# A change to a kernel

A Trainium2 kernel in raw Bass. Each change is traced through the code before it is run; then its result is given, and at the end why.

## The inputs

From the reference program:

~~~python
kernel_name = 'mk_cond_seq_d2_seqx_r2_f8a922'
~~~

The reference program's inputs, by name, type and shape:

~~~text
x: float32 [2, 2048, 512]
cond_256: float32 [2, 128]
L0_cond_norm_w: float32 [512, 128]
L0_cond_up_w: float32 [4096, 512]
L0_cond_down_w: float32 [512, 2048]
L1_cond_Wd: float32 [128, 512]
L1_cond_bd: float32 [128]
L1_cond_Wu: float32 [512, 128]
L1_cond_bu: float32 [512]
L1_cond_Wdd: float32 [65536, 128]
L1_cond_bdd: float32 [65536]
L1_cond_Wdu: float32 [65536, 128]
L1_cond_bdu: float32 [65536]
~~~

## The kernel

This version passes the check below.

~~~python
from contextlib import ExitStack
import numpy as np
import concourse.bass as bass
from concourse import mybir
from concourse.alu_op_type import AluOpType as ALU
F32 = mybir.dt.float32
F16 = mybir.dt.float16
F8 = mybir.dt.float8e4
I32 = mybir.dt.int32
ACT = mybir.ActivationFunctionType
AX_X = mybir.AxisListType.X
AR = bass.bass_isa.ReduceOp
P = 128
B, S, D = 2, 2048, 512
FF = 2048
H = 128
BN = 128
TB = 512
WIDTHS = [TB] * (B * S // TB - 1) + [TB // 2] * 2
NB = len(WIDTHS)
FIRST = [sum(WIDTHS[:i]) for i in range(NB)]
BATCH = [t // S for t in FIRST]
KD = D // P
NP = FF // P
UW = 2 * P
QG = 4
EPS_RMS = 1e-6
EPS_QUANT = 1e-5
DELTA_SCALE = 0.1
ROUND = 1.5 * 2.0 ** 23
EXP_MASK = 0x7F800000
RSQRT_SEED = 0x5F3759DF
NEWTON = 3
U_EXP, X_EXP = 14, 9
NG_HALF = BN * D // (4 * 512)
NG = 2 * NG_HALF
STEPS = NB * NP
EARLY = 2
DW_FIRST, DW_LAST = 4, 82
ASSEMBLE = DW_LAST + 1
def groups_of_step(p):
    if not DW_FIRST <= p <= DW_LAST:
        return range(0)
    def before(q):
        q -= q % NP == NP - 1
        return EARLY + max(q - DW_FIRST, 0) * (NG - EARLY) // (DW_LAST + 1 - DW_FIRST)
    return range(before(p), before(p + 1))
PARKED = (0, 1, 2)
ADAPTER_STEP = {3: ASSEMBLE + 2, 0: 5 * NP + 12, 4: 6 * NP + 2, 5: 7 * NP + 2, 6: 8 * NP + 2}
BACK_STEP = {0: 5 * NP + 9, 2: 7 * NP + 6, 1: 8 * NP + 6}
TAIL = (2, 7), (1, 8)
ADAPTERS = list(ADAPTER_STEP) + list(TAIL[0] + TAIL[1])
TENANTS = [[("x", 0), ("x", 4), ("x", 8)],
           [("x", 1), ("x", 5), ("back", 2)],
           [("x", 2), ("x", 6), ("back", 1)],
           [("x", 3), ("back", 0), ("x", 7)]]
FIRST_IN = [1, 0, 0, 0]
def seat(kind, i):
    return next((slot, t.index((kind, i))) for slot, t in enumerate(TENANTS) if (kind, i) in t)
SQUARES = 8
GROUP_MAX = (3, 7, 14)
STAT_PAIR = 12
def aux_plan():
    def adapter(n):
        return [("mid", n)] + [("up", n, k) for k in range(KD)]
    uses = [("scale", 0), ("stat", 0), ("dw", 0), ("rs", 0), ("dw", 1)]
    for p in range(STEPS):
        i, j = divmod(p, NP)
        uses += [("dw", g) for g in groups_of_step(p)]
        if j == STAT_PAIR and i + 1 < NB:
            uses.append(("stat", i + 1))
        for n, step in ADAPTER_STEP.items():
            if p == step:
                uses += adapter(n)
        if j == NP - 2 and i + 1 < NB:
            uses.append(("rs", i + 1))
        if j == NP - 1 and i > 0:
            uses += [("y", i - 1, k) for k in range(KD)]
    for two in TAIL:
        uses += [("mid", n) for n in two] + [("up", n, k) for n in two for k in range(KD)]
    return {key: n for n, key in enumerate(uses)}
def build(nc, x, cond, norm_w, up_w, down_w, Wd, bd, Wu, bu, Wdd, bdd, Wdu, bdu, out):
    aux = aux_plan()
    aux_keys = list(aux)
    with ExitStack() as ctx:
        def sb(name, shape, dt=F32):
            return ctx.enter_context(nc.sbuf_tensor(name, shape, dt))
        def sem(name):
            return ctx.enter_context(nc.semaphore(name))
        u_hi = sb("u_hi", [P, NP, KD, UW], F16)
        u_lo = sb("u_lo", [P, NP, KD, UW], F16)
        wq = sb("wq", [P, NP, D], F8)
        x_sb = sb("x_sb", [P, 4, KD, TB])
        x_hi = sb("x_hi", [P, KD, TB], F16)
        x_lo = sb("x_lo", [P, KD, TB], F16)
        h_sb = sb("h_sb", [P, NP, TB])
        q_sb = sb("q_sb", [P, NP, TB], F16)
        w_ring = sb("w_ring", [P, 4, 1024])
        gelu = sb("gelu", [P, 2, TB])
        tmp = sb("tmp", [P, 2, TB])
        work = sb("work", [P, TB])
        stage = sb("stage", [P, 2, TB])
        l1_wd = sb("l1_wd", [P, B, KD, BN])
        l1_wu = sb("l1_wu", [P, B, D])
        yscale = sb("yscale", [P, TB])
        hmax = sb("hmax", [P, TB])
        hstep = sb("hstep", [P, TB])
        qscale = sb("qscale", [P, TB])
        ident = sb("ident", [P, P])
        ones = sb("ones", [P, 1])
        cond_sb = sb("cond_sb", [P, 32])
        bd_sb = sb("bd_sb", [P, 1])
        bu_sb = sb("bu_sb", [P, KD])
        cs = sb("cs", [P, KD, B])
        cs_max = sb("cs_max", [P, B])
        cs_all = sb("cs_all", [P, B])
        cs_pow = sb("cs_pow", [P, B])
        cs_mul = sb("cs_mul", [P, B])
        cs_x = sb("cs_x", [P, KD, B])
        um = sb("um", [P, NP])
        um_all = sb("um_all", [P, NP])
        um_pow = sb("um_pow", [P, NP])
        um_mul = sb("um_mul", [P, NP])
        unscale = sb("unscale", [P, B, NP])
        dabs = sb("dabs", [P, 8])
        dsum = sb("dsum", [P, 1])
        dsum_all = sb("dsum_all", [P, 1])
        wmean = sb("wmean", [P, 1])
        wmul = sb("wmul", [P, 1])
        ms = sb("ms", [P, KD])
        ms_half = sb("ms_half", [P, KD])
        rs = sb("rs", [P, 2, KD])
        rs_t = sb("rs_t", [P, KD])
        u_raw = q_sb[:, :, :].rearrange("p c t -> p (c t)").bitcast(F32).rearrange(
            "p (s k m) -> p s k m", s=4, k=KD)
        d_raw = x_sb[:, 3, :, :].rearrange("p (s c) t -> p s (c t)", s=2)
        norm_raw = stage[:, 0, :]
        up_ps = [ctx.enter_context(nc.psum_tensor(f"up_ps{n}", [P, TB], F32)) for n in range(4)]
        aux_ps = [ctx.enter_context(nc.psum_tensor(f"aux_ps{n}", [P, TB], F32)) for n in range(4)]
        def bank(*key):
            return aux_ps[aux[key] % 4]
        s_small = sem("s_small")
        s_u = [sem(f"s_u{n}") for n in range(4)]
        s_d = [sem(f"s_d{n}") for n in range(2)]
        s_w = [sem(f"s_w{n}") for n in range(4)]
        s_x = [sem(f"s_load_x{n}") for n in range(4)]
        s_x0 = [sem(f"s_load_first{k}") for k in range(KD)]
        s_move = [sem(f"s_move{n}") for n in range(2)]
        s_store = [sem(f"s_store{n}") for n in range(4)]
        s_last_store = sem("s_last_store")
        s_zero = sem("s_zero")
        s_const = sem("s_const")
        s_gate = sem("s_gate")
        s_val = sem("s_val")
        s_aux = sem("s_aux")
        s_last = sem("s_last")
        s_um = sem("s_um")
        s_uma = sem("s_uma")
        s_umul = sem("s_umul")
        s_uhi = sem("s_uhi")
        s_ulo = sem("s_ulo")
        s_table = sem("s_table")
        s_cs = sem("s_cs")
        s_cm = sem("s_cm")
        s_cma = sem("s_cma")
        s_ms = sem("s_ms")
        s_sq = sem("s_sq")
        s_sqr = sem("s_sqr")
        s_rs = sem("s_rs")
        s_xs = sem("s_xs")
        s_xhi = sem("s_xhi")
        s_xlo = sem("s_xlo")
        s_gelu = sem("s_gelu")
        s_h = sem("s_h")
        s_gm = sem("s_gm")
        s_m = sem("s_m")
        s_ma = sem("s_ma")
        s_qm = sem("s_qm")
        s_q = sem("s_q")
        s_y = sem("s_y")
        s_x1 = sem("s_x1")
        s_relu = sem("s_relu")
        s_out = sem("s_out")
        s_dabs = sem("s_dabs")
        s_dsum = sem("s_dsum")
        s_dsuma = sem("s_dsuma")
        s_wq = sem("s_wq")
        s_stage = sem("s_stage")
        s_l1w = sem("s_l1w")
        s_chain = sem("s_chain")
        def aux_ready(eng, *key):
            eng.wait_ge(s_aux, aux[key] + 1)
        def reader_done(key):
            kind, i = key[:2]
            def position(n):
                return ADAPTERS.index(n) if n in ADAPTERS else 0
            return {
                "scale": (s_cs, 1),
                "stat": (s_ms, i + 1),
                "rs": (s_xs, KD * (i + 1)),
                "dw": (s_stage, i + 1),
                "y": (s_x1, KD * i + key[-1] + 1),
                "mid": (s_relu, position(i) + 1),
                "up": (s_out, KD * position(i) + key[-1] + 1),
            }[kind]
        block = ctx.enter_context(nc.Block())
        def arrived(kind, i):
            slot, n = seat(kind, i)
            return s_x[slot], 16 * (n + 1 - FIRST_IN[slot])
        def left(kind, i):
            slot, n = seat(kind, i)
            return s_store[slot], 16 * (n + 1)
        def on_chip(kind, i):
            return x_sb[:, seat(kind, i)[0], :, 0:WIDTHS[i]]
        def in_dram(dram, i):
            return dram[:, :, FIRST[i]:FIRST[i] + WIDTHS[i]]
        @block.sync
        def _(sp):
            def load_u(j):
                if j >= 4:
                    sp.wait_ge(s_ulo, j - 3)
                sp.dma_start(u_raw[:, j % 4, :, :], up_w[j]).then_inc(s_u[j % 4], 16)
            def load_d(n):
                if 2 <= n < 10:
                    sp.wait_ge(s_dabs, n - 1)
                elif n >= 10:
                    sp.wait_ge(s_wq, n - 9)
                sp.dma_start(d_raw[:, n % 2, :], down_w[n % 8]).then_inc(s_d[n % 2], 16)
            def load_w(n):
                if n >= 4:
                    sp.wait_ge(s_aux, aux["dw", (n - 4) // 2] + 1)
                src = Wdd if n < NG else Wdu
                sp.dma_start(w_ring[:, n % 4, :], src[n % NG]).then_inc(s_w[n % 4], 16)
            def load(kind, i):
                slot, n = seat(kind, i)
                if n:
                    sp.wait_ge(*left(*TENANTS[slot][n - 1]))
                if (kind, i) == ("x", 3):
                    sp.wait_ge(s_wq, 8)
                if kind == "back":
                    sp.wait_ge(*left("x", i))
                    sp.dma_start(on_chip(kind, i), in_dram(out, i)).then_inc(s_x[slot], 16)
                else:
                    sp.dma_start(on_chip(kind, i), in_dram(x, i)).then_inc(s_x[slot], 16)
            def load_first():
                for k in range(KD):
                    sp.dma_start(on_chip("x", 0)[:, k, :], in_dram(x, 0)[:, k, :])\
                        .then_inc(s_x0[k], 16)
            def park(i):
                sp.wait_ge(s_x1, KD * (i + 1))
                sp.dma_start(in_dram(out, i), on_chip("x", i)).then_inc(left("x", i)[0], 16)
            def store(i):
                tenant = ("back" if i in PARKED else "x", i)
                sp.wait_ge(s_out, KD * (ADAPTERS.index(i) + 1))
                sp.dma_start(in_dram(out, i), on_chip(*tenant)).then_inc(left(*tenant)[0], 16)
            load_first()
            sp.dma_start(norm_raw, norm_w).then_inc(s_small, 16)
            sp.wait_ge(s_zero, 1)
            sp.dma_start(cond_sb[:, 0:B], cond).then_inc(s_small, 16)
            sp.dma_start(bd_sb[:, :], bd).then_inc(s_small, 16)
            sp.dma_start(bu_sb[:, :], bu).then_inc(s_small, 16)
            load_u(0)
            for n in range(2 * EARLY):
                load_w(n)
                if n == 1:
                    load_u(1)
            load_u(2)
            for g in groups_of_step(DW_FIRST):
                load_w(2 * g)
                load_w(2 * g + 1)
            for p in range(STEPS):
                i, j = divmod(p, NP)
                if i == 0 and j + 3 < NP:
                    load_u(j + 3)
                if i == 0 and j % 2 == 0:
                    load_d(j // 2)
                if i == 1 and j < 8:
                    load_d(8 + j)
                if p >= DW_FIRST:
                    for g in groups_of_step(p + 1):
                        load_w(2 * g)
                        load_w(2 * g + 1)
                if p == DW_LAST:
                    for n, parts in ((2 * NG, (Wd, bdd)), (2 * NG + 1, (Wu, bdu))):
                        sp.wait_ge(s_aux, aux["dw", (n - 4) // 2] + 1)
                        for c, part in enumerate(parts):
                            sp.dma_start(w_ring[:, n % 4, 512 * c:512 * c + 512], part)\
                                .then_inc(s_w[n % 4], 16)
                if j == 2 and i - 2 in PARKED:
                    park(i - 2)
                if j == 4 and i + 1 < NB:
                    load("x", i + 1)
                for n in ADAPTERS:
                    if p == ADAPTER_STEP.get(n, STEPS) + 3:
                        store(n)
                    if p == BACK_STEP.get(n):
                        load("back", n)
            for n in ADAPTERS[-4:-1]:
                store(n)
            n = ADAPTERS[-1]
            for k in range(KD):
                sp.wait_ge(s_out, KD * (NB - 1) + k + 1)
                sp.dma_start(in_dram(out, n)[:, k, :], on_chip("x", n)[:, k, :])\
                    .then_inc(s_last_store, 16)
            for slot, tenants in enumerate(TENANTS):
                if tenants[-1][1] == n:
                    sp.wait_ge(s_last_store, 16 * KD)
                else:
                    sp.wait_ge(*left(*tenants[-1]))
        @block.gpsimd
        def _(pool):
            pool.memset(ones[:, :], 1.0).then_inc(s_const, 1)
            pool.memset(ident[:, :], 1.0).then_inc(s_const, 1)
            pool.wait_ge(s_const, 2)
            pool.affine_select(out=ident[:, :], in_=ident[:, :], compare_op=ALU.is_equal, fill=0.0,
                               base=0, pattern=[[-1, P]], channel_multiplier=1).then_inc(s_const, 1)
            def all_u(j):
                pool.wait_ge(s_um, j + 1)
                pool.partition_all_reduce(um_all[:, j:j + 1], um[:, j:j + 1], P, AR.absmax)\
                    .then_inc(s_uma, 1)
            def all_h(i):
                w = WIDTHS[i]
                pool.wait_ge(s_m, i + 1)
                pool.partition_all_reduce(work[:, 0:w], hmax[:, 0:w], P, AR.absmax)\
                    .then_inc(s_ma, 1)
            pool.wait_ge(s_cm, 1)
            pool.partition_all_reduce(cs_all[:, :], cs_max[:, :], P, AR.absmax).then_inc(s_cma, 1)
            for j in range(NP):
                all_u(j)
            all_h(0)
            pool.wait_ge(s_dsum, 1)
            pool.partition_all_reduce(dsum_all[:, :], dsum[:, :], P, AR.add).then_inc(s_dsuma, 1)
            for i in range(1, NB):
                all_h(i)
        @block.scalar
        def _(act):
            def squares(i, ks):
                w = WIDTHS[i]
                for k in ks:
                    if i == 0:
                        act.wait_ge(s_x0[k], 16)
                    elif k == 0:
                        act.wait_ge(*arrived("x", i))
                    n = (KD - 1) * i + k - 1
                    if k == 0:
                        if i:
                            act.wait_ge(s_gm, 2 * (i - 1) + 1)
                        dst = work[:, 0:w]
                    else:
                        if k <= 2 and i:
                            act.wait_ge(s_xlo, KD * i)
                        if k > 2:
                            act.wait_ge(s_sqr, n - 1)
                        dst = tmp[:, k % 2, 0:w]
                    act.activation(dst, x_sb[:, i % 4, k, 0:w], ACT.Square).then_inc(s_sq, 1)
            def x_high(i):
                w = WIDTHS[i]
                if i:
                    act.wait_ge(s_val, NP * i)
                for k in range(KD):
                    act.wait_ge(s_xs, KD * i + k + 1)
                    act.activation(x_hi[:, k, 0:w], tmp[:, k % 2, 0:w], ACT.Copy)\
                        .then_inc(s_xhi, 1)
            def u_high(j):
                act.wait_ge(s_umul, 3 * j + 1)
                act.activation(u_hi[:, j, :, :], u_raw[:, j % 4, :, :], ACT.Copy,
                               scale=um_mul[:, j:j + 1]).then_inc(s_uhi, 1)
            def down_abs(n):
                act.wait_ge(s_d[n % 2], 16 * (n // 2 + 1))
                act.activation(d_raw[:, n % 2, :], d_raw[:, n % 2, :], ACT.Abs,
                               accum_out=dabs[:, n:n + 1]).then_inc(s_dabs, 1)
            def stage_group(g):
                aux_ready(act, "dw", g)
                if g >= 2:
                    act.wait_ge(s_move[g % 2], 16 * B * (g // 2))
                act.activation(stage[:, g % 2, :], bank("dw", g)[:, :], ACT.Copy)\
                    .then_inc(s_stage, 1)
                act.wait_ge(s_stage, g + 1)
                for b in range(B):
                    rows = stage[b:b + 97:32, g % 2, :]
                    if g < NG_HALF:
                        dst = l1_wd[g:g + 97:32, b, :, :].rearrange("q k n -> q (k n)")
                    else:
                        dst = l1_wu[g - NG_HALF:g - NG_HALF + 97:32, b, :]
                    act.dma_start(dst, rows).then_inc(s_move[g % 2], 16)
            def adapter_relu(n):
                a = ADAPTERS.index(n)
                aux_ready(act, "mid", n)
                if a >= 2:
                    aux_ready(act, "up", ADAPTERS[a - 2], KD - 1)
                w = WIDTHS[n]
                act.activation(stage[:, a % 2, 0:w], bank("mid", n)[:, 0:w], ACT.Relu,
                               bias=bd_sb[:, 0:1]).then_inc(s_relu, 1)
            act.wait_ge(s_const, 1)
            act.activation(ms_half[:, 0:1], ones[:, :], ACT.Gelu).then_inc(s_table, 1)
            squares(0, range(KD))
            u_high(0)
            x_high(0)
            u_high(1)
            for g in range(EARLY):
                stage_group(g)
            for p in range(STEPS):
                i, j = divmod(p, NP)
                if i == 0 and j + 2 < NP:
                    u_high(j + 2)
                act.wait_ge(s_gate, p + 1)
                if i == 0:
                    act.wait_ge(s_umul, 3 * (j + 1))
                if p >= 2:
                    act.wait_ge(s_h, p - 1)
                w = WIDTHS[i]
                act.activation(gelu[:, p % 2, 0:w], up_ps[2 * (p % 2)][:, 0:w], ACT.Gelu,
                               scale=unscale[:, BATCH[i], j:j + 1]).then_inc(s_gelu, 1)
                if i == 0 and j % 2 == 1:
                    down_abs(j // 2)
                if j > 0:
                    for g in groups_of_step(p - 1):
                        stage_group(g)
                if 0 <= j - SQUARES < KD - 1 and i + 1 < NB:
                    squares(i + 1, range(2) if j == SQUARES else (j - SQUARES + 1,))
                for n, step in ADAPTER_STEP.items():
                    if p == step + 1:
                        adapter_relu(n)
                if j == NP - 1 and i + 1 < NB:
                    x_high(i + 1)
                if j == NP - 1:
                    for g in groups_of_step(p):
                        stage_group(g)
            for n in ADAPTERS[-4:]:
                adapter_relu(n)
        @block.tensor
        def _(pe):
            def take(*key):
                n = aux[key]
                if n >= 4:
                    pe.wait_ge(*reader_done(aux_keys[n - 4]))
                return aux_ps[n % 4]
            def up_half(p, half, sem_):
                i, j = divmod(p, NP)
                ps = up_ps[2 * (p % 2) + (1 - half)]
                w = WIDTHS[i]
                cols = slice(P * half, P * half + P)
                for k in range(KD):
                    if j == 0 and half == 1:
                        pe.wait_ge(s_xhi, KD * i + k + 1)
                        pe.wait_ge(s_xlo, KD * i + k + 1)
                    whi, wlo = u_hi[:, j, k, cols], u_lo[:, j, k, cols]
                    xhi, xlo = x_hi[:, k, 0:w], x_lo[:, k, 0:w]
                    pe.matmul(ps[:, 0:w], whi, xhi, start=(k == 0), stop=False)
                    pe.matmul(ps[:, 0:w], whi, xlo, start=False, stop=False)
                    mm = pe.matmul(ps[:, 0:w], wlo, xhi, start=False, stop=(k == KD - 1))
                mm.then_inc(sem_, 1)
            def pair(p):
                if p < NP:
                    pe.wait_ge(s_uhi, p + 1)
                    pe.wait_ge(s_ulo, p + 1)
                if p >= 2:
                    pe.wait_ge(s_gelu, p - 1)
                up_half(p, 1, s_gate)
                if p >= 2:
                    pe.wait_ge(s_h, p - 1)
                up_half(p, 0, s_val)
            def adapter_group(g):
                ps = take("dw", g)
                for q in range(4):
                    n = 2 * g + q // 2
                    if q % 2 == 0:
                        pe.wait_ge(s_w[n % 4], 16 * (n // 4 + 1))
                    mm = pe.matmul(ps[32 * q:32 * q + 32, :], cond_sb[:, :],
                                   w_ring[:, n % 4, 512 * (q % 2):512 * (q % 2) + 512],
                                   start=True, stop=True)
                mm.then_inc(s_aux, 1)
            def stat(i):
                ps = take("stat", i)
                pe.wait_ge(s_sqr, (KD - 1) * (i + 1))
                for t in range(WIDTHS[i] // P):
                    mm = pe.matmul(ps[:, t:t + 1], work[:, P * t:P * t + P], ones[:, :],
                                   start=True, stop=True)
                mm.then_inc(s_aux, 1)
            def spread_rs(i):
                ps = take("rs", i)
                pe.wait_ge(s_rs, i + 1)
                for t in range(WIDTHS[i] // P):
                    mm = pe.transpose(ps[:, P * t:P * t + P],
                                      rs[:, i % 2, t:t + 1].to_broadcast([P, P]), ident[:, :])
                mm.then_inc(s_aux, 1)
            def down(i, k):
                ps = take("y", i, k)
                w = WIDTHS[i]
                if k == 0:
                    pe.wait_ge(s_q, NP * (i + 1))
                    pe.wait_ge(s_wq, 8)
                for c in range(NP):
                    mm = pe.matmul(ps[:, 0:w], wq[:, c, P * k:P * k + P], q_sb[:, c, 0:w],
                                   start=(c == 0), stop=(c == NP - 1))
                mm.then_inc(s_aux, 1)
            def last_down(i):
                w = WIDTHS[i]
                banks = up_ps
                for c in range(NP):
                    pe.wait_ge(s_q, NP * i + c + 1)
                    for k in range(KD):
                        mm = pe.matmul(banks[k][:, 0:w], wq[:, c, P * k:P * k + P],
                                       q_sb[:, c, 0:w],
                                       start=(c == 0), stop=(c == NP - 1))
                        if c == NP - 1:
                            mm.then_inc(s_last, 1)
            def adapter_mid(i):
                kind = "back" if i in PARKED else "x"
                ps = take("mid", i)
                w = WIDTHS[i]
                pe.wait_ge(s_l1w, 4)
                if kind == "back":
                    pe.wait_ge(*arrived(kind, i))
                for k in range(KD):
                    if kind == "x":
                        pe.wait_ge(s_x1, KD * i + k + 1)
                    mm = pe.matmul(ps[:, 0:w], l1_wd[:, BATCH[i], k, :], on_chip(kind, i)[:, k, :],
                                   start=(k == 0), stop=(k == KD - 1))
                mm.then_inc(s_aux, 1)
            def adapter_up(i):
                a = ADAPTERS.index(i)
                w = WIDTHS[i]
                pe.wait_ge(s_relu, a + 1)
                for k in range(KD):
                    ps = take("up", i, k)
                    pe.matmul(ps[:, 0:w], l1_wu[:, BATCH[i], P * k:P * k + P], stage[:, a % 2, 0:w],
                              start=True, stop=True).then_inc(s_aux, 1)
            pe.wait_ge(s_const, 3)
            pe.wait_ge(s_small, 64)
            ps = take("scale", 0)
            for k in range(KD):
                mm = pe.matmul(ps[:, B * k:B * k + B], norm_raw[:, P * k:P * k + P],
                               cond_sb[:, 0:B], start=True, stop=True)
            mm.then_inc(s_aux, 1)
            stat(0)
            adapter_group(0)
            spread_rs(0)
            adapter_group(1)
            for p in range(STEPS):
                i, j = divmod(p, NP)
                pair(p)
                for g in groups_of_step(p):
                    adapter_group(g)
                if j == STAT_PAIR and i + 1 < NB:
                    stat(i + 1)
                for n, step in ADAPTER_STEP.items():
                    if p == step:
                        adapter_mid(n)
                    if p == step + 1:
                        adapter_up(n)
                if j == NP - 2 and i + 1 < NB:
                    spread_rs(i + 1)
                if j == NP - 1:
                    if i > 0:
                        for k in range(KD):
                            down(i - 1, k)
            for two in TAIL:
                if two == TAIL[-1]:
                    last_down(NB - 1)
                for n in two:
                    adapter_mid(n)
                for n in two:
                    adapter_up(n)
        @block.vector
        def _(dve):
            links = [0]
            def link(ins):
                ins.then_inc(s_chain, 1)
                links[0] += 1
                dve.wait_ge(s_chain, links[0])
            def power_of_two(pow_, mul, top, exp, last):
                link(dve.tensor_scalar(mul, top, 1e-30, None, ALU.max))
                link(dve.tensor_scalar(pow_.bitcast(I32), mul.bitcast(I32), EXP_MASK, None,
                                       ALU.bitwise_and))
                ins = dve.tensor_scalar(mul.bitcast(I32), pow_.bitcast(I32), -1.0,
                                        float((254 + exp) * 2 ** 23), ALU.mult, ALU.add)
                last(ins)
            def u_max(j):
                dve.wait_ge(s_u[j % 4], 16 * (j // 4 + 1))
                dve.tensor_reduce(um[:, j:j + 1],
                                  u_raw[:, j % 4, :, :].rearrange("p k m -> p (k m)"), AX_X,
                                  ALU.max, apply_absolute_value=True).then_inc(s_um, 1)
            def u_scale(j):
                dve.wait_ge(s_uma, j + 1)
                power_of_two(um_pow[:, j:j + 1], um_mul[:, j:j + 1], um_all[:, j:j + 1], U_EXP,
                             lambda ins: ins.then_inc(s_umul, 1))
                for b in range(B):
                    dve.tensor_scalar(unscale[:, b, j:j + 1], um_pow[:, j:j + 1],
                                      2.0 ** -(U_EXP + X_EXP), cs_pow[:, b:b + 1],
                                      ALU.mult, ALU.mult).then_inc(s_umul, 1)
            def u_low(j):
                dve.wait_ge(s_uhi, j + 1)
                dve.wait_ge(s_umul, 3 * j + 1)
                flat = lambda t: t.rearrange("p k m -> p (k m)")
                dve.scalar_tensor_tensor(out=flat(u_lo[:, j, :, :]),
                                         in0=flat(u_raw[:, j % 4, :, :]),
                                         scalar=um_mul[:, j:j + 1], in1=flat(u_hi[:, j, :, :]),
                                         op0=ALU.mult, op1=ALU.subtract).then_inc(s_ulo, 1)
            def condition():
                aux_ready(dve, "scale", 0)
                ins = dve.tensor_scalar(cs[:, :, :].rearrange("p k b -> p (k b)"),
                                        bank("scale", 0)[:, 0:KD * B], 1.0, None, ALU.add)
                ins.then_inc(s_cs, 1)
                dve.wait_ge(s_cs, 1)
                dve.tensor_reduce(cs_max[:, :], cs[:, :, :].rearrange("p k b -> p b k"), AX_X,
                                  ALU.max, apply_absolute_value=True).then_inc(s_cm, 1)
            def condition_scale():
                dve.wait_ge(s_cma, 1)
                power_of_two(cs_pow[:, :], cs_mul[:, :], cs_all[:, :], X_EXP, link)
                for b in range(B):
                    link(dve.tensor_scalar(cs_x[:, :, b], cs[:, :, b], cs_mul[:, b:b + 1], None,
                                           ALU.mult))
            def add_squares(i, ks):
                for k in ks:
                    dve.wait_ge(s_sq, KD * i + k + 1)
                    n = (KD - 1) * i + k
                    if k > 1:
                        dve.wait_ge(s_sqr, n - 1)
                    w = WIDTHS[i]
                    dve.tensor_tensor(work[:, 0:w], work[:, 0:w], tmp[:, k % 2, 0:w], ALU.add)\
                        .then_inc(s_sqr, 1)
            def rsqrt(i):
                aux_ready(dve, "stat", i)
                w = WIDTHS[i] // P
                ins = dve.tensor_scalar(ms[:, 0:w], bank("stat", i)[:, 0:w], 1.0 / D, EPS_RMS,
                                        ALU.mult, ALU.add)
                ins.then_inc(s_ms, 1)
                dve.wait_ge(s_ms, i + 1)
                if i == 0:
                    dve.wait_ge(s_table, 1)
                a, half, t, y = ms[:, 0:w], ms_half[:, 0:w], rs_t[:, 0:w], rs[:, i % 2, 0:w]
                link(dve.tensor_scalar(half, a, -0.5, None, ALU.mult))
                link(dve.tensor_scalar(t.bitcast(I32), a.bitcast(I32), 1, None,
                                       ALU.logical_shift_right))
                link(dve.tensor_scalar(y.bitcast(I32), t.bitcast(I32), -1.0, float(RSQRT_SEED),
                                       ALU.mult, ALU.add))
                for n in range(NEWTON):
                    link(dve.tensor_tensor(t, y, y, ALU.mult))
                    link(dve.tensor_tensor(t, t, half, ALU.mult))
                    ins = dve.scalar_tensor_tensor(out=y, in0=t, scalar=1.5, in1=y,
                                                   op0=ALU.add, op1=ALU.mult)
                    if n < NEWTON - 1:
                        link(ins)
                ins.then_inc(s_rs, 1)
            def xs(i, k):
                w = WIDTHS[i]
                if k == 0:
                    aux_ready(dve, "rs", i)
                    dve.wait_ge(s_sqr, (KD - 1) * (i + 1))
                if k >= 2:
                    dve.wait_ge(s_xlo, KD * i + k - 1)
                dve.scalar_tensor_tensor(
                    out=tmp[:, k % 2, 0:w], in0=bank("rs", i)[:, 0:w],
                    scalar=cs_x[:, k, BATCH[i]:BATCH[i] + 1], in1=x_sb[:, i % 4, k, 0:w],
                    op0=ALU.mult, op1=ALU.mult).then_inc(s_xs, 1)
            def x_low(i, k):
                w = WIDTHS[i]
                dve.wait_ge(s_xhi, KD * i + k + 1)
                dve.wait_ge(s_xs, KD * i + k + 1)
                dve.tensor_tensor(x_lo[:, k, 0:w], tmp[:, k % 2, 0:w], x_hi[:, k, 0:w],
                                  ALU.subtract).then_inc(s_xlo, 1)
            def prepare(i):
                for k in range(KD):
                    x_low(i, k)
                    if k + 2 < KD:
                        xs(i, k + 2)
            def multiply(p):
                i, j = divmod(p, NP)
                dve.wait_ge(s_val, p + 1)
                dve.wait_ge(s_gelu, p + 1)
                if i == 0:
                    dve.wait_ge(s_umul, 3 * (j + 1))
                else:
                    dve.wait_ge(s_q, p + 1 - NP)
                w = WIDTHS[i]
                dve.scalar_tensor_tensor(out=h_sb[:, j, 0:w], in0=up_ps[2 * (p % 2) + 1][:, 0:w],
                                         scalar=unscale[:, BATCH[i], j:j + 1],
                                         in1=gelu[:, p % 2, 0:w], op0=ALU.mult, op1=ALU.mult)\
                    .then_inc(s_h, 1)
            def group_max(i, g):
                c = QG * g
                dve.wait_ge(s_h, NP * i + c + QG)
                w = WIDTHS[i]
                src = h_sb[:, c:c + QG, 0:w].rearrange("p c t -> p t c")
                if g == 0:
                    if i:
                        dve.wait_ge(s_ma, i)
                    link(dve.tensor_reduce(hmax[:, 0:w], src, AX_X, ALU.max,
                                           apply_absolute_value=True))
                    return
                if g == 2 and i + 1 < NB:
                    aux_ready(dve, "stat", i + 1)
                link(dve.tensor_reduce(work[:, 0:w], src, AX_X, ALU.max, apply_absolute_value=True))
                ins = dve.tensor_tensor(hmax[:, 0:w], hmax[:, 0:w], work[:, 0:w], ALU.max)
                if g == NP // QG - 1:
                    ins.then_inc(s_m, 1)
                else:
                    ins.then_inc(s_gm, 1)
                    dve.wait_ge(s_gm, 2 * i + g)
            def scales(i):
                w = WIDTHS[i]
                dve.wait_ge(s_ma, i + 1)
                link(dve.tensor_scalar(hstep[:, 0:w], work[:, 0:w], EPS_QUANT, 1.0 / 127.0,
                                       ALU.max, ALU.mult))
                link(dve.reciprocal(qscale[:, 0:w], hstep[:, 0:w]))
            def y_scale(i):
                w = WIDTHS[i]
                link(dve.tensor_scalar(yscale[:, 0:w], hstep[:, 0:w], wmean[:, 0:1], None, ALU.mult))
            def q_product(i, c):
                w = WIDTHS[i]
                h = h_sb[:, c, 0:w]
                dve.tensor_tensor(h, h, qscale[:, 0:w], ALU.mult).then_inc(s_qm, 1)
            def q_round(i, c):
                w = WIDTHS[i]
                if c == 0 and i:
                    aux_ready(dve, "y", i - 1, KD - 1)
                dve.wait_ge(s_qm, NP * i + c + 1)
                dve.tensor_scalar(q_sb[:, c, 0:w], h_sb[:, c, 0:w], ROUND, -ROUND, ALU.add,
                                  ALU.add).then_inc(s_q, 1)
            def residual_product(i, k):
                w = WIDTHS[i]
                if i == NB - 1:
                    dve.wait_ge(s_last, k + 1)
                    y = up_ps[k][:, 0:w]
                else:
                    aux_ready(dve, "y", i, k)
                    y = bank("y", i, k)[:, 0:w]
                dve.tensor_tensor(y, y, yscale[:, 0:w], ALU.mult).then_inc(s_y, 1)
                return y
            def residual(i, ks):
                y = residual_product(i, ks[0])
                for k in ks:
                    ahead = residual_product(i, k + 1) if k + 1 in ks else None
                    xk = on_chip("x", i)[:, k, :]
                    dve.wait_ge(s_y, KD * i + k + 1)
                    dve.tensor_tensor(xk, y, xk, ALU.add).then_inc(s_x1, 1)
                    y = ahead
            def finish(i, k):
                aux_ready(dve, "up", i, k)
                w = WIDTHS[i]
                xk = on_chip("back" if i in PARKED else "x", i)[:, k, :]
                dve.scalar_tensor_tensor(out=xk, in0=bank("up", i, k)[:, 0:w],
                                         scalar=bu_sb[:, k:k + 1], in1=xk,
                                         op0=ALU.add, op1=ALU.add).then_inc(s_out, 1)
            def down_mean():
                dve.wait_ge(s_dabs, 8)
                dve.tensor_reduce(dsum[:, :], dabs[:, :], AX_X, ALU.add).then_inc(s_dsum, 1)
            def down_scale():
                dve.wait_ge(s_dsuma, 1)
                link(dve.tensor_scalar(wmean[:, :], dsum_all[:, :], 1.0 / (D * FF), 1e-5,
                                       ALU.mult, ALU.max))
                link(dve.reciprocal(wmul[:, :], wmean[:, :]))
            def down_quantise(n):
                dve.wait_ge(s_d[n % 2], 16 * (4 + n // 2 + 1))
                raw = d_raw[:, n % 2, :]
                link(dve.tensor_scalar(raw, raw, wmul[:, 0:1], 1.0, ALU.mult, ALU.min))
                link(dve.tensor_scalar(raw, raw, -1.0, ROUND, ALU.max, ALU.add))
                dve.tensor_scalar(wq[:, 2 * n:2 * n + 2, :].rearrange("p c d -> p (c d)"), raw,
                                  ROUND, None, ALU.subtract, saturate=False).then_inc(s_wq, 1)
            def assemble():
                for n in range(2):
                    dve.wait_ge(s_move[n], 16 * B * NG // 2)
                for n, dst in ((0, l1_wd[:, :, :, :].rearrange("p b k n -> p b (k n)")),
                               (1, l1_wu[:, :, :])):
                    slot = (2 * NG + n) % 4
                    dve.wait_ge(s_w[slot], 16 * (NG // 2) + 32)
                    for b in range(B):
                        link(dve.tensor_tensor(dst[:, b, :], dst[:, b, :],
                                               w_ring[:, slot, 512:1024], ALU.add))
                        dve.scalar_tensor_tensor(out=dst[:, b, :], in0=dst[:, b, :],
                                                 scalar=DELTA_SCALE, in1=w_ring[:, slot, 0:512],
                                                 op0=ALU.mult, op1=ALU.add).then_inc(s_l1w, 1)
            dve.memset(cond_sb[:, :], 0.0).then_inc(s_zero, 1)
            add_squares(0, range(1, KD))
            condition()
            u_max(0)
            condition_scale()
            u_scale(0)
            rsqrt(0)
            u_low(0)
            xs(0, 0)
            xs(0, 1)
            prepare(0)
            u_max(1)
            u_scale(1)
            for p in range(STEPS):
                i, j = divmod(p, NP)
                if i == 0:
                    if j + 2 < NP:
                        u_max(j + 2)
                    if j + 1 < NP:
                        u_low(j + 1)
                    if j + 2 < NP:
                        u_scale(j + 2)
                if i:
                    if j == 0:
                        q_product(i - 1, 0)
                    if j + 1 < NP:
                        q_product(i - 1, j + 1)
                    q_round(i - 1, j)
                if j == NP - 1 and i + 1 < NB:
                    xs(i + 1, 0)
                    xs(i + 1, 1)
                multiply(p)
                if 1 <= j - SQUARES < KD and i + 1 < NB:
                    add_squares(i + 1, (j - SQUARES,))
                if j == STAT_PAIR + 1 and i + 1 < NB:
                    rsqrt(i + 1)
                if j in GROUP_MAX:
                    group_max(i, GROUP_MAX.index(j))
                if i == 1 and j < 8:
                    down_quantise(j)
                if p == ASSEMBLE:
                    assemble()
                for n, step in ADAPTER_STEP.items():
                    if p == step + 2:
                        for k in range(KD):
                            finish(n, k)
                if j == NP - 1:
                    if i + 1 < NB:
                        prepare(i + 1)
                    group_max(i, NP // QG - 1)
                    if i == 0:
                        down_mean()
                        scales(i)
                        down_scale()
                    else:
                        y_scale(i - 1)
                        residual(i - 1, range(0, 1))
                        scales(i)
                        residual(i - 1, range(1, KD))
            i = NB - 1
            q_product(i, 0)
            for c in range(NP):
                if c + 1 < NP:
                    q_product(i, c + 1)
                q_round(i, c)
                for a in range(2):
                    if c - 8 - 4 * a in (0, 1):
                        for k in (0, 1):
                            finish(TAIL[0][a], 2 * (c - 8 - 4 * a) + k)
            y_scale(i)
            residual(i, range(KD))
            for n in TAIL[1]:
                for k in range(KD):
                    finish(n, k)
def kernel(x, cond_256, L0_cond_norm_w, L0_cond_up_w, L0_cond_down_w, L1_cond_Wd, L1_cond_bd,
           L1_cond_Wu, L1_cond_bu, L1_cond_Wdd, L1_cond_bdd, L1_cond_Wdu, L1_cond_bdu):
    import concourse.bacc as bacc
    from concourse.bass_utils import run_bass_kernel_spmd
    lay = {
        "x": np.asarray(x).reshape(B * S, KD, P).transpose(2, 1, 0),
        "cond": np.asarray(cond_256).T,
        "norm_w": np.asarray(L0_cond_norm_w).T,
        "up_w": np.asarray(L0_cond_up_w).reshape(2, NP, P, KD, P).transpose(1, 4, 3, 0, 2)
            .reshape(NP, P, KD, UW),
        "down_w": np.asarray(L0_cond_down_w).reshape(D, NP // 2, 2, P).transpose(1, 3, 2, 0)
            .reshape(NP // 2, P, 2 * D),
        "Wd": np.asarray(L1_cond_Wd).reshape(BN, KD, P).transpose(2, 1, 0).reshape(P, KD * BN),
        "bd": np.asarray(L1_cond_bd).reshape(BN, 1),
        "Wu": np.asarray(L1_cond_Wu).T,
        "bu": np.asarray(L1_cond_bu).reshape(KD, P).T,
        "Wdd": np.asarray(L1_cond_Wdd).reshape(BN, KD, 4, NG_HALF, H).transpose(3, 4, 2, 1, 0)
            .reshape(NG_HALF, H, 2, 1024).transpose(0, 2, 1, 3).reshape(NG, H, 1024),
        "bdd": np.asarray(L1_cond_bdd).reshape(BN, KD, P).transpose(2, 1, 0).reshape(P, KD * BN),
        "Wdu": np.asarray(L1_cond_Wdu).reshape(D, 4, NG_HALF, H).transpose(2, 3, 1, 0)
            .reshape(NG_HALF, H, 2, 1024).transpose(0, 2, 1, 3).reshape(NG, H, 1024),
        "bdu": np.asarray(L1_cond_bdu).reshape(D, BN).T,
    }
    nc = bacc.Bacc("TRN2", target_bir_lowering=False, num_devices=1)
    arrays, args = {}, []
    for name, a in lay.items():
        a = np.ascontiguousarray(a)
        arrays[f"in_{name}"] = a
        args.append(nc.dram_tensor(f"in_{name}", a.shape, mybir.dt.from_np(a.dtype),
                                   kind="ExternalInput").ap())
    args.append(nc.dram_tensor("out", (P, KD, B * S), F32, kind="ExternalOutput").ap())
    build(nc, *args)
    got = run_bass_kernel_spmd(nc, [arrays], core_ids=[0]).results[0]["out"]
    return np.ascontiguousarray(got.transpose(2, 1, 0)).reshape(B, S, D)
~~~

## The check

Each version is built for the chip and then run in the instruction-level simulator with its race detector on. The run must end, and the outputs must be finite and agree with the reference within bounds. A version can fail by a data race, a semaphore race, a deadlock, NaN or inf, wrong values, a read of memory that it has not written, or a refusal by the build. The simulator fills memory that was never written with NaN and refuses most reads of bytes that still belong to an earlier tile.

## Change 1, to the kernel above

~~~diff
--- before.py
+++ after.py
@@ -36,7 +36,7 @@
 NG = 2 * NG_HALF
 STEPS = NB * NP
 EARLY = 2
-DW_FIRST, DW_LAST = 4, 82
+DW_FIRST, DW_LAST = 4, 81
 ASSEMBLE = DW_LAST + 1
 def groups_of_step(p):
     if not DW_FIRST <= p <= DW_LAST:
@@ -46,8 +46,8 @@
         return EARLY + max(q - DW_FIRST, 0) * (NG - EARLY) // (DW_LAST + 1 - DW_FIRST)
     return range(before(p), before(p + 1))
 PARKED = (0, 1, 2)
-ADAPTER_STEP = {3: ASSEMBLE + 2, 0: 5 * NP + 12, 4: 6 * NP + 2, 5: 7 * NP + 2, 6: 8 * NP + 2}
-BACK_STEP = {0: 5 * NP + 9, 2: 7 * NP + 6, 1: 8 * NP + 6}
+ADAPTER_STEP = {3: ASSEMBLE + 2, 0: 5 * NP + 11, 4: 6 * NP + 2, 5: 7 * NP + 2, 6: 8 * NP + 2}
+BACK_STEP = {0: 5 * NP + 8, 2: 7 * NP + 6, 1: 8 * NP + 6}
 TAIL = (2, 7), (1, 8)
 ADAPTERS = list(ADAPTER_STEP) + list(TAIL[0] + TAIL[1])
 TENANTS = [[("x", 0), ("x", 4), ("x", 8)],
@@ -295,18 +295,16 @@
                         store(n)
                     if p == BACK_STEP.get(n):
                         load("back", n)
-            for n in ADAPTERS[-4:-1]:
+            for n in TAIL[0]:
                 store(n)
-            n = ADAPTERS[-1]
-            for k in range(KD):
-                sp.wait_ge(s_out, KD * (NB - 1) + k + 1)
-                sp.dma_start(in_dram(out, n)[:, k, :], on_chip("x", n)[:, k, :])\
-                    .then_inc(s_last_store, 16)
-            for slot, tenants in enumerate(TENANTS):
-                if tenants[-1][1] == n:
-                    sp.wait_ge(s_last_store, 16 * KD)
-                else:
-                    sp.wait_ge(*left(*tenants[-1]))
+            for a, tenant in ((NB - 2, ("back", TAIL[1][0])), (NB - 1, ("x", TAIL[1][1]))):
+                for k in range(KD):
+                    sp.wait_ge(s_out, KD * a + k + 1)
+                    sp.dma_start(in_dram(out, tenant[1])[:, k, :], on_chip(*tenant)[:, k, :])\
+                        .then_inc(s_last_store, 16)
+            sp.wait_ge(s_last_store, 16 * 2 * KD)
+            for n in ADAPTERS[:-2]:
+                sp.wait_ge(*left("back" if n in PARKED else "x", n))
         @block.gpsimd
         def _(pool):
             pool.memset(ones[:, :], 1.0).then_inc(s_const, 1)
@@ -401,8 +399,6 @@
                 stage_group(g)
             for p in range(STEPS):
                 i, j = divmod(p, NP)
-                if i == 0 and j + 2 < NP:
-                    u_high(j + 2)
                 act.wait_ge(s_gate, p + 1)
                 if i == 0:
                     act.wait_ge(s_umul, 3 * (j + 1))
@@ -411,6 +407,8 @@
                 w = WIDTHS[i]
                 act.activation(gelu[:, p % 2, 0:w], up_ps[2 * (p % 2)][:, 0:w], ACT.Gelu,
                                scale=unscale[:, BATCH[i], j:j + 1]).then_inc(s_gelu, 1)
+                if i == 0 and j + 2 < NP:
+                    u_high(j + 2)
                 if i == 0 and j % 2 == 1:
                     down_abs(j // 2)
                 if j > 0:
@@ -435,31 +433,40 @@
                 if n >= 4:
                     pe.wait_ge(*reader_done(aux_keys[n - 4]))
                 return aux_ps[n % 4]
-            def up_half(p, half, sem_):
+            def up_chunk(p, half, k):
                 i, j = divmod(p, NP)
-                ps = up_ps[2 * (p % 2) + (1 - half)]
-                w = WIDTHS[i]
+                w = WIDTHS[i]
+                ps = up_ps[2 * (p % 2) + (1 - half)][:, 0:w]
                 cols = slice(P * half, P * half + P)
-                for k in range(KD):
-                    if j == 0 and half == 1:
-                        pe.wait_ge(s_xhi, KD * i + k + 1)
-                        pe.wait_ge(s_xlo, KD * i + k + 1)
-                    whi, wlo = u_hi[:, j, k, cols], u_lo[:, j, k, cols]
-                    xhi, xlo = x_hi[:, k, 0:w], x_lo[:, k, 0:w]
-                    pe.matmul(ps[:, 0:w], whi, xhi, start=(k == 0), stop=False)
-                    pe.matmul(ps[:, 0:w], whi, xlo, start=False, stop=False)
-                    mm = pe.matmul(ps[:, 0:w], wlo, xhi, start=False, stop=(k == KD - 1))
-                mm.then_inc(sem_, 1)
+                whi, wlo = u_hi[:, j, k, cols], u_lo[:, j, k, cols]
+                xhi, xlo = x_hi[:, k, 0:w], x_lo[:, k, 0:w]
+                pe.matmul(ps, whi, xhi, start=(k == 0), stop=False)
+                pe.matmul(ps, whi, xlo, start=False, stop=False)
+                mm = pe.matmul(ps, wlo, xhi, start=False, stop=(k == KD - 1))
+                if k == KD - 1:
+                    mm.then_inc(s_gate if half else s_val, 1)
             def pair(p):
-                if p < NP:
+                i, j = divmod(p, NP)
+                if i == 0:
                     pe.wait_ge(s_uhi, p + 1)
                     pe.wait_ge(s_ulo, p + 1)
                 if p >= 2:
                     pe.wait_ge(s_gelu, p - 1)
-                up_half(p, 1, s_gate)
+                if j == 0:
+                    if p >= 2:
+                        pe.wait_ge(s_h, p - 1)
+                    for k in range(KD):
+                        pe.wait_ge(s_xhi, KD * i + k + 1)
+                        pe.wait_ge(s_xlo, KD * i + k + 1)
+                        up_chunk(p, 1, k)
+                        up_chunk(p, 0, k)
+                    return
+                for k in range(KD):
+                    up_chunk(p, 1, k)
                 if p >= 2:
                     pe.wait_ge(s_h, p - 1)
-                up_half(p, 0, s_val)
+                for k in range(KD):
+                    up_chunk(p, 0, k)
             def adapter_group(g):
                 ps = take("dw", g)
                 for q in range(4):
@@ -660,9 +667,11 @@
                 dve.wait_ge(s_xs, KD * i + k + 1)
                 dve.tensor_tensor(x_lo[:, k, 0:w], tmp[:, k % 2, 0:w], x_hi[:, k, 0:w],
                                   ALU.subtract).then_inc(s_xlo, 1)
-            def prepare(i):
+            def prepare(i, aside={}):
                 for k in range(KD):
                     x_low(i, k)
+                    if k in aside:
+                        aside[k]()
                     if k + 2 < KD:
                         xs(i, k + 2)
             def multiply(p):
@@ -781,17 +790,13 @@
             u_low(0)
             xs(0, 0)
             xs(0, 1)
-            prepare(0)
-            u_max(1)
-            u_scale(1)
+            prepare(0, {0: lambda: u_max(1), 2: lambda: u_scale(1)})
             for p in range(STEPS):
                 i, j = divmod(p, NP)
-                if i == 0:
+                if i == 0 and j + 1 < NP:
+                    u_low(j + 1)
                     if j + 2 < NP:
                         u_max(j + 2)
-                    if j + 1 < NP:
-                        u_low(j + 1)
-                    if j + 2 < NP:
                         u_scale(j + 2)
                 if i:
                     if j == 0:
@@ -803,6 +808,10 @@
                     xs(i + 1, 0)
                     xs(i + 1, 1)
                 multiply(p)
+                for n, step in ADAPTER_STEP.items():
+                    if p == step + 2:
+                        for k in range(KD):
+                            finish(n, k)
                 if 1 <= j - SQUARES < KD and i + 1 < NB:
                     add_squares(i + 1, (j - SQUARES,))
                 if j == STAT_PAIR + 1 and i + 1 < NB:
@@ -813,10 +822,6 @@
                     down_quantise(j)
                 if p == ASSEMBLE:
                     assemble()
-                for n, step in ADAPTER_STEP.items():
-                    if p == step + 2:
-                        for k in range(KD):
-                            finish(n, k)
                 if j == NP - 1:
                     if i + 1 < NB:
                         prepare(i + 1)
~~~

### Trace

1. Hunks in diff order.
 - DW_LAST 82→81, so ASSEMBLE is 82: touches the `groups_of_step` rate, `w_ring` and `s_w`, `s_move`, `s_l1w`.
 - ADAPTER_STEP[3] becomes 84, ADAPTER_STEP[0] goes from 92 to 91, BACK_STEP[0] from 89 to 88: touches the aux bank rotation, `s_aux`, `s_out`, `x_sb` slot 3.
 - Sync tail: both last tiles stored per k on `s_last_store`, with final waits rewritten.
 - Scalar: `u_high(j + 2)` moves behind the Gelu.
 - Tensor: `up_half` becomes `up_chunk`; at j == 0 the two halves interleave over `up_ps` banks.
 - Vector: `prepare(0)` gains asides; u_low goes before u_max; `finish` moves to directly after `multiply`.

2. Constants: NB = 9, STEPS = 144, NG = 64. `before(q)` is 2 + (q-4)*62//78. At q = 4 it gives 2; at q = 80 it gives 62 (76*62 = 4712, //78 = 60); at q = 81 it gives 63; at q = 82 it gives 64. Group 62 runs at step 80, group 63 at step 81, and all 64 are covered. A q of 79 is pulled to 78, giving 60, so groups 60 and 61 both run at step 79.

3. Are the last weight loads safe? At p = 81 sync waits for `aux["dw", 62] + 1`, then loads n = 128 and 129 into slots 0 and 1. Group 62 used n = 124 and 125, which are those slots, so its readers are done. The DVE waits for 16*32+32 = 544; each slot gets 32 + 2 transfers, or 544. Group 63 is staged at scalar step 82 (j = 2, p-1 = 81), and `s_move` reaches 16*2*32 = 1024 on each side for `assemble` at 82. This holds together.

4. Early u path: ACT has u_high(0) and u_high(1) before the loop, then u_high(2) after Gelu(0). DVE step 0 runs u_low(1), which needs `s_uhi` 2: present. At step 1, u_low(2) needs u_high(2), behind Gelu(0), which needs only `s_gate` 1 and `s_umul` 3. PE pair(0) needs `s_ulo` 1. A middle trip, step 7: u_low(8) needs u_high(8), behind Gelu(6), which needs `s_h` 5, already given by multiply(4). No cycle. `load_u(j)` still waits for `s_ulo` j-3, and u_low follows u_high by `s_uhi`. The last trip, j = 14, does u_low(15) only.

5. Asides: u_max(1) after x_low(0,0) needs only `s_u[1]`, and sync issues load_u(1) without waiting on DVE beyond `s_zero`, `s_aux` being untouched by n = 1. u_scale(1) after k = 2 needs GpSimd's reduction of `um`, and `cs_pow` is written by condition_scale earlier. ACT's u_high(1) comes after x_high(0), which needs xs(0,3); DVE issues that after x_low(0,1), before the u_scale. No loop.

6. Interleaved halves: bank 2*(p%2) and bank 2*(p%2)+1 are different PSUM banks, so one half's start does not clear the other's written bits; the Trainium skill's PSUM page limits that clearing to one bank. Both waits (`s_gelu` and `s_h` at p-1) now precede the first write. multiply(p-2) on DVE does not depend on pair(p). Fine.

7. Adapter 3: mid at 84, up at 85, finish at 86, store at 87, back load at 88 waiting for `left("x", 3)`. Planned uses at step 84 are mid and four ups; at step 85 nothing else uses aux. PE order equals plan order.

8. Adapter 0 now has step 91 = 5*16 + 11. Does PE order still match the plan? `aux_plan` at p = 91 adds `("mid", 0)` and `("up", 0, 0..3)` together. At p = 92, j = 12 = STAT_PAIR, it adds `("stat", 6)`. With mid numbered m, the ups are m+1..m+4 and the stat is m+5. PE however runs `adapter_mid(0)` at 91, then at 92 `stat(i + 1)`, which stands before the adapter loop, and only then `adapter_up(0)`. Stat therefore runs before the four ups. At the old step 92 the plan had stat, mid, ups, and PE ran stat, mid, then ups at 93: matched.

9. Consequence at PE step 92: `stat(6)` calls `take("stat", 6)` with n = m+5. It waits for `reader_done(aux_keys[m+1])`, that is `("up", 0, 0)`: `(s_out, KD * position(0) + 0 + 1)`. Position of 0 in ADAPTERS (3, 0, 4, ...) is 1, so `s_out` must reach 5. Adapter 3 has given exactly 4.

10. Can the fifth increment come from elsewhere? Only `finish` increments `s_out`. The next one is finish(0, 0) at p == step + 2 = 93, after `multiply(93)` on the DVE. multiply(93) waits for `s_val` 94, given by pair(93), which PE issues after step 92. PE is held by the wait in stat(6). Even if finish were reached, up(0, 0) itself sits behind the stat. The cycle closes: PE stat(6) → s_out 5 → DVE finish(0,0) → s_val 94 → PE pair(93). ACT halts at Gelu(93), waiting for `s_gate` 94; sync halts at store(0) at p = 94.

11. Would a false `s_aux` match give a race first? Stat's increment would be number m+2, which `aux_ready("up", 0, 0)` expects, but stat never issues its matmul. adapter_relu(0) at ACT step 92 waits for m+1, given by mid, and is right.

12. Remaining places: the other adapters run mid at j = 2 and ups at j = 3, clear of stat. In the tail, `s_out` positions 7 and 8 fit `KD * a + k + 1`, `s_last_store` totals 128, and the `left` waits are met by issued stores. `finish` placed earlier touches only `bank("up")` and x tiles.

13. Weighing: everything before step 92 appears ordered, and no earlier fault was found. The stat/up inversion at step 92 is fixed by program order, holds on every schedule, and stops PE for ever before any wrong data is read. A deadlock is forecast.

Verdict before the run: it deadlocks (chance of passing: 2 in 100).

### Result

The version deadlocked.

~~~text
DeadlockException: Deadlock detected!
simulate(): machine quiescent with 9 timeline(s) still parked — deadlock:
  Core 0: PE waits for DVE, DVE waits for PE.
  Core 0: PE is stuck at I-4896 (EventSemaphore, just before kernel.py:484): s_out (Sem158) is 4 and must be >= 5. DVE I-8223 (TensorScalarPtr, kernel.py:752) would add 1, but comes 2 instructions after I-8220, where DVE is stuck; 31 more instructions would add to it.
  Core 0: DVE is stuck at I-8220 (EventSemaphore, just before kernel.py:686): s_val (Sem129) is 93 and must be >= 94. PE I-4935 (Matmult, kernel.py:445) would add 1, but comes 33 instructions after I-4896, where PE is stuck; 50 more instructions would add to it.
  Core 0: ACT is stuck at I-1352 (EventSemaphore, just before kernel.py:408): s_gate (Sem128) is 93 and must be >= 94. PE I-4922 (Matmult, kernel.py:445) would add 1, but comes 21 instructions after I-4896, where PE is stuck; 50 more instructions would add to it.
  Core 0: PL is stuck at I-497 (PartitionAllReduce, kernel.py:322): s_m (Sem151) is 5 and must be >= 6. DVE I-8298 (TensorTensor, kernel.py:704) would add 1, but comes 44 instructions after I-8220, where DVE is stuck; 3 more instructions would add to it.
  Core 0: SP is stuck at I-399 (DMACopy, kernel.py:255): s_out (Sem158) is 4 and must be >= 8. DVE I-8223 (TensorScalarPtr, kernel.py:752) would add 1, but comes 2 instruction
~~~

## Trying a fix

Steps 8 to 10 found it: PE I-4896 is the `s_out` wait of `stat(6)`, 4 against 5; DVE I-8220 is `multiply(93)`, `s_val` 93 against 94. Moving `stat` behind the ups keeps that wait, so the ups belong one pair earlier.

~~~diff
--- before.py
+++ after.py
@@ -47,5 +47,5 @@
     return range(before(p), before(p + 1))
 PARKED = (0, 1, 2)
-ADAPTER_STEP = {3: ASSEMBLE + 2, 0: 5 * NP + 11, 4: 6 * NP + 2, 5: 7 * NP + 2, 6: 8 * NP + 2}
+ADAPTER_STEP = {3: ASSEMBLE + 2, 0: 5 * NP + 10, 4: 6 * NP + 2, 5: 7 * NP + 2, 6: 8 * NP + 2}
 BACK_STEP = {0: 5 * NP + 8, 2: 7 * NP + 6, 1: 8 * NP + 6}
 TAIL = (2, 7), (1, 8)
~~~

Mid now runs at 90, the ups at 91 and `stat(6)` at 92, as `aux_plan` numbers them. Its wait for `s_out` 5 is met by `finish(0, 0)` after `multiply(92)`, whose `pair(92)` precedes the stat. The back load at 88 still precedes mid, which waits for its arrival, and the store at 93 follows the finish at 92. The remaining risk is a fault in the tail, which the run never reached; its counts agree. Chance of passing: 91 in 100.

The patched version passed the check.

The run confirms that the mid at 90 and the ups at 91 remove the cycle, and that the tail stores, unreached before, pass; the patched version was not run on a chip. The patch cures the fault and adds no wait. With the back load kept at 88, it gives up one step between that load and adapter 0's mid. Another place is `5 * NP + 12`, which takes back part of the change and was not run with the rest of it.

## Why change 1 failed

The rule is in `take`: a bank use may wait only for a reader that can finish without work which PE issues later. For an adapter run inside the loop, `aux_plan` numbers a mid and its ups together, PE issues the ups one step after, and DVE reads them one step later still. Before the change, stat(6) preceded adapter 0's mid in plan and issue alike, so it waited for none of its ups. The cycle consists of semaphore waits in program order, so a chip would hang as well (not run).

The trace in hindsight. The forecast was right, and by the real cause. Steps 8 to 10 decided it.

Step 12 is false where it says "the other adapters run mid at j = 2 and ups at j = 3". Adapter 3 runs its mid at 84, j = 4, and its ups at 85, j = 5, as step 7 has it. Its conclusion, clear of stat, still holds for the other adapters run inside the loop. Its last sentence leaves out `bu_sb`, which `finish` also reads and which nothing writes after its load. The first run stopped before the tail stores of step 12; the patched version keeps those lines and passed with them.

To carry over. When a step constant moves in a kernel that numbers shared PSUM banks by a separate plan, compare the plan's order with the engine's issue order at the new step and the one after. Look above all for a bank use that falls between two parts the plan numbers together but the engine issues a step apart. Then check that the reader of the bank's previous use can finish without anything the waiting engine issues later.
